# Vision transformer block: token embedding, recurrent scan, attention, MLP and ternary layer

A Trainium2 kernel in raw Bass, and a series of changes to it. Each change is traced through the code, then its result is given.

The kernel embeds 512 patch rows as four tiles of 128 rows, summing patch products and a position product in PSUM banks 0 to 3, and ACT copies the sums into `h`. A sixteen-step tanh scan, attention over 32 images, a GELU MLP and a Hadamard-rotated ternary layer with quantised activations follow. Most matrix products use an fp32r high part, which ACT usually writes, and a low part that DVE or Pool gets by subtraction, and the PE adds three partial products. SBUF is short, so spaces such as `hb2_space`, `o_hi_space` and `o_lo_space` are carved into several views used at different times. Each engine runs its own stream in a block, and named semaphores order every hand-over between engines.

## The inputs

The reference program's inputs, by name, type and shape:

~~~text
x: float32 [32, 3, 64, 64]
L0_tok_W: float32 [256, 768]
L0_tok_b: float32 [256]
L0_tok_pos_emb: float32 [16, 256]
L0_attn_Wg: float32 [256, 1]
L0_attn_bg: float32 [1]
L0_attn_Wq: float32 [256, 256]
L0_attn_Wk: float32 [256, 16]
L0_attn_Wv: float32 [256, 16]
L0_attn_Wo: float32 [256, 256]
L0_attn_A: float32 [256, 256]
L0_attn_Wb: float32 [256, 256]
L0_attn_Wc: float32 [256, 256]
L0_attn_Dp: float32 [256]
L0_attn_W1: float32 [256, 1024]
L0_attn_b1: float32 [1024]
L0_attn_W2: float32 [1024, 256]
L0_attn_b2: float32 [256]
L0_attn_ln1_w: float32 [256]
L0_attn_ln1_b: float32 [256]
L0_attn_ln2_w: float32 [256]
L0_attn_ln2_b: float32 [256]
L0_attn_skip_gate: float32 [1]
L0_ffn_weight: float32 [256, 256]
~~~

## The kernel

This version passes the check below. Parts that the changes do not touch are left out, as marked.

~~~python
from contextlib import ExitStack
import numpy as np
import concourse.bass as bass
from concourse import mybir
F32 = mybir.dt.float32
F32R = mybir.dt.float32r
ALU = mybir.AluOpType
ACT = mybir.ActivationFunctionType
AX = mybir.AxisListType
P = 128
B = 32
NP = 4
T = NP * NP
PS = 16
CH = 3
D = 256
C = D // P
H = 16
HD = D // H
HPC = P // HD
R = B * T
NT = R // P
TPT = T // NT
KT = CH * PS * PS // P
F = 4 * D
FJ = F // P
TOPK = T // 4
EPS = 1e-5
ROUND = 1.5 * 2.0 ** 23
QMAX, QMIN = 7.0, -8.0
NW = 8
# ... lines 32 to 44 left out
def vit_block(nc, x, tok_W, tok_b, tok_pos, Wg, bg, Wq, Wk, Wv, Wo, A, Wb, Wc, Dp, W1, b1, W2, b2,
              ln1_w, ln1_b, ln2_w, ln2_b, skip_gate, ffn_w, consts, row_sel, out):
    with ExitStack() as ctx:
        def sb(name, shape, dt=F32):
            return ctx.enter_context(nc.sbuf_tensor(name, shape, dt))
        def sem(name):
            return ctx.enter_context(nc.semaphore(name))
        cst = sb("cst", [P, 2 * P + 2 * HPC + T * T + C * D])
        o = P
        ident = cst[:, 0:P]
        mask_k = cst[:, o:o + HPC]
        mask_v = cst[:, o + HPC:o + 2 * HPC]
        o += 2 * HPC
        spread = cst[:, o:o + P]
        o += P
        earlier = cst[:, o:o + T * T]
        hadamard = cst[:, o + T * T:]
        sel = sb("sel", [T + 1, R])
        posb = sb("posb", [T + 1, D])
        a_in = sb("a_in", [P, C, D])
        AT = sb("AT", [P, C, D])
        def carve(tensor, *shapes):
            at, views = 0, []
            for shape in shapes:
                size = int(np.prod(shape))
                names = " ".join("abcd"[:len(shape)])
                views.append(tensor[:, at:at + size].rearrange(f"p ({names}) -> p {names}",
                                                               **dict(zip("abcd", shape))))
                at += size
            return views
        early = sb("early", [P, CH * (PS * NP * PS + C * PS * PS)])
        x_in, w_in = carve(early, (CH, PS * NP * PS), (CH, C, PS * PS))
        kblk, dw, db = carve(early, (B, HPC, T), (D,), (D,))
        early_r = sb("early_r", [P, 2 * KT * (R + D)], F32R)
        xT_hi, xT_lo, tokWT_hi, tokWT_lo = carve(early_r, (KT, R), (KT, R), (KT, D), (KT, D))
        g_hi, g_lo, hid_hi, hid_lo, ternT_hi, ternT_lo, quantT, g2_lo_b = carve(
# ... lines 81 to 83 left out
        vblk = [carve(t, (B // 2, HPC, HD))[0] for t in (proj_in, early)]
        def halves(name, chunks, cols):
            return sb(name + "_hi", [P, chunks, cols], F32R), sb(name + "_lo", [P, chunks, cols], F32R)
        proj_r = sb("proj_r", [P, 4 * C * D + 4 * C * P], F32R)
# ... lines 88 to 97 left out
        def hidden(p, part, j):
            if p == 0:
                return (g_hi, g_lo)[part][:, j]
            if part == 0:
                return g2_hi[:, j]
            return g2_lo_a[:, j] if j < FJ // 2 else g2_lo_b[:, j - FJ // 2]
# ... lines 104 to 109 left out
        ln2b = sb("ln2b", [P, C])
        b1c = sb("b1c", [P, FJ])
        wg_row = sb("wg_row", [P, D])
        b2_row = sb("b2_row", [P, D])
        dp_row = sb("dp_row", [P, D])
        l1w_row = sb("l1w_row", [P, D])
        l1b_row = sb("l1b_row", [P, D])
        bg_col = sb("bg_col", [P, 1])
        sg_col = sb("sg_col", [P, 1])
        fw_in = sb("fw_in", [P, C, D])
        neg_half = sb("neg_half", [P, NT])
        h = sb("h", [P, NT, D])
        hb2_space = sb("hb2_space", [P, NT * D])
        (hb2,), (gt, eq, junk) = carve(hb2_space, (NT, D)), carve(hb2_space, (T, T), (T, T), (D,))
        gt, eq = gt[0:B], eq[0:B]
        _, v_masked = carve(hb2_space, (2 * D,), (HPC, NT, HD))
        base2 = hb2
        xhat = sb("xhat", [P, NT, D])
        skip = xhat
        x2 = sb("x2", [P, NT, D])
        hc = x2
        xn_space = sb("xn_space", [P, C * R])
        xn, = carve(xn_space, (C, R))
        krep = xn_space[:, 0:R]
        vT = xn_space[0:HD, R:2 * R]
        xn2, = carve(xn_space, (2, C, D))
        xn_hi_space = sb("xn_hi_space", [P, C * R], F32R)
        xn_lo_space = sb("xn_lo_space", [P, C * R], F32R)
        (xn_hi,), (xn_lo,) = carve(xn_hi_space, (C, R)), carve(xn_lo_space, (C, R))
        (xn2_hi,), (xn2_lo,) = carve(xn_hi_space, (2, C, D)), carve(xn_lo_space, (2, C, D))
        q_space = sb("q_space", [P, B * C * T])
        (qT,), (x2hat,), (o_rows,) = carve(q_space, (B, C, T)), carve(q_space, (NT, D)), carve(q_space, (NT, D))
        pT = sb("pT", [P, B * C * T])
        f_rows, = carve(pT, (NT, D))
        tern, = carve(pT, (C, D))
        prob_space = sb("prob_space", [P, B * C * T])
        (prob,), (head_rows,), (quant,) = [carve(prob_space, shape) for shape in ((2, 32, T), (2, 512), (NT, D))]
        wpos, wneg = carve(prob_space, (C, D), (C, D))
        o_hi_space = sb("o_hi_space", [P, C * R], F32R)
        o_lo_space = sb("o_lo_space", [P, C * R], F32R)
        (oT_hi,), (oT_lo,) = carve(o_hi_space, (C, R)), carve(o_lo_space, (C, R))
        (h2T_hi,), (h2T_lo,) = carve(o_hi_space, (NT, C, P)), carve(o_lo_space, (NT, C, P))
        stats = sb("stats", [P, NT, 6])
        mv = sb("mv", [P, NT, 2])
        var = sb("var", [P, NT])
        rstd = sb("rstd", [P, NT])
        hid = sb("hid", [P, C, R])
        v_sd = sb("v_sd", [P, B, HD])
        smax = sb("smax", [P, 2, 32])
        ssum = sb("ssum", [P, 2, 32])
        srec = sb("srec", [P, 2, 32])
        sc_rows = sb("sc_rows", [P, NT])
        sc = sb("sc", [B, T])
        rank = sb("rank", [B, T])
# ... lines 164 to 171 left out
        bank = [ctx.enter_context(nc.psum_tensor(f"bank{i}", [P, 512], F32)) for i in range(8)]
        def scan_bank(m, par):
            return bank[2 * m + par]
# ... lines 175 to 194 left out
        k_done, krep_ready, kblk_ready = sem("k_done"), sem("krep_ready"), sem("kblk_ready")
        v_done, vT_ready, vsd_done, vsd_ready = sem("v_done"), sem("vT_ready"), sem("vsd_done"), sem("vsd_ready")
        vblk_act, vblk_dve, o_rows_done, o_rows_ready = sem("vblk_act"), sem("vblk_dve"), sem("o_rows_done"), sem("o_rows_ready")
        q0_done, q1_done, q0_ready, q1_ready = sem("q0_done"), sem("q1_done"), sem("q0_ready"), sem("q1_ready")
        s_done, s_shifted = sem("s_done"), sem("s_shifted")
        exp_done, prob_ready, pT_done, pT_ready = sem("exp_done"), sem("prob_ready"), sem("pT_done"), sem("pT_ready")
        o_done, o_hi, o_lo = sem("o_done"), sem("o_hi"), sem("o_lo")
        mask_ready, skip_ready, hc_ready, hb2_ready = sem("mask_ready"), sem("skip_ready"), sem("hc_ready"), sem("hb2_ready")
        y_done, x2_ready, base2_ready, var2, rstd2 = sem("y_done"), sem("x2_ready"), sem("base2_ready"), sem("var2"), sem("rstd2")
        x2hat_ready, x2hat_T, xn2_c0, xn2_c1, xn2_split = (
            sem("x2hat_ready"), sem("x2hat_T"), sem("xn2_c0"), sem("xn2_c1"), sem("xn2_split"))
        up_done, gelu_done, g_even, g_odd, down_done = (
            sem("up_done"), sem("gelu_done"), sem("g_even"), sem("g_odd"), sem("down_done"))
        var3, rstd3, h2_ready, h2_T, h2T_hi_s, h2T_lo_s = (
            sem("var3"), sem("rstd3"), sem("h2_ready"), sem("h2_T"), sem("h2T_hi_s"), sem("h2T_lo_s"))
        had_done, quant_ready, quant_T, quantT_ready = sem("had_done"), sem("quant_ready"), sem("quant_T"), sem("quantT_ready")
        wsc_ready = sem("wsc_ready")
        tern_ready, tern_T, ternT_hi_s, ternT_split = sem("tern_ready"), sem("tern_T"), sem("ternT_hi_s"), sem("ternT_split")
        fin_done, var4, rstd4, out_ready = sem("fin_done"), sem("var4"), sem("rstd4"), sem("out_ready")
        dve_done = sem("dve_done")
        pool_done = sem("pool_done")
        block = ctx.enter_context(nc.Block())
        units = [(c, part) for c in range(CH) for part in ("w", 0, 1)]
        def unit_bank(u):
            return bank[4 + u % 4]
        def pair_cols(p):
            return slice(p * 2 * P, (p + 1) * 2 * P)
        def tile_cols(t):
            return slice(t * P, (t + 1) * P)
        down_bank = [bank[7], bank[4], bank[5], bank[6]]
        def norm1_bank(p, c):
            return bank[(6, 4)[p] + c]
        def norm2_bank(p, c):
            return bank[6] if c == 0 else (bank[7], bank[5])[p]
        def group_patches(engine, c, part):
            half = PS // 2
            src = x_in[:, c].rearrange("p (r j q) -> p j r q", r=PS, j=NP)[:, :, part * half:(part + 1) * half]
            dst = x_by_patch[:, c, part].rearrange("p j (r q) -> p j r q", r=half)
            return engine.tensor_copy(dst, src)
        @block.sync
        def _(sp):
# ... lines 236 to 242 left out
            for dst, src in ((ln1w, ln1_w), (ln1b, ln1_b), (ln2w, ln2_w), (ln2b, ln2_b)):
                sp.dma_start(dst[:], src.rearrange("(a p) -> p a", p=P), allow_slow_non_contiguous=True).then_inc(ld_ln, 16)
            sp.dma_start(wk_in[:], Wk.rearrange("(a p) n -> p a n", p=P)).then_inc(ld_wkv, 16)
            sp.dma_start(wv_in[:], Wv.rearrange("(a p) n -> p a n", p=P)).then_inc(ld_wkv, 16)
# ... lines 247 to 256 left out
            sp.dma_start(w1_in[:], W1.rearrange("(a p) n -> p a n", p=P)).then_inc(ld_w1, 16)
            sp.dma_start(b1c[:], b1.rearrange("(a p) -> p a", p=P), allow_slow_non_contiguous=True).then_inc(ld_w1, 16)
            sp.dma_start(w2_in[:], W2.rearrange("(a p) n -> p a n", p=P)).then_inc(ld_w2, 16)
            for t in range(NT):
# ... lines 261 to 264 left out
        def _(pe):
            def tr(dst, src, identity=None):
                return nc.tensor.transpose(dst, src, ident if identity is None else identity)
            def product(dst, lhs, rhs, first=True, last=True, check=False, parts=((0, 0), (1, 0), (0, 1))):
                passes = [(i, a, b) for a, b in parts for i in range(len(lhs))
                          if lhs[i][a] is not None and rhs[i][b] is not None]
                for n, (i, a, b) in enumerate(passes):
                    ins = nc.tensor.matmul(dst, lhs[i][a], rhs[i][b], start=first and n == 0,
                                           stop=last and n == len(passes) - 1, skip_group_check=check)
                return ins
            rhs_hi_part, rhs_lo_part = ((0, 0), (1, 0)), ((0, 1),)
            def unit_transposes(u):
                c, part = units[u]
                if u >= 4:
                    pe.wait_ge(unit_lo, u - 3)
                dst = unit_bank(u)
                if part == "w":
                    pe.wait_ge(ld_w[c], 16)
                    for hf in range(2):
                        for a in range(C):
                            k = hf * C + a
                            ins = tr(dst[:, k * P:(k + 1) * P], w_in[:, c, a, hf * P:(hf + 1) * P])
                else:
                    pe.wait_ge((x_grouped_dve, x_grouped_pool)[part], c + 1)
                    for j in range(NP):
                        ins = tr(dst[:, j * P:(j + 1) * P], x_by_patch[:, c, part, j])
                ins.then_inc(unit_T, 1)
            def patch_product(k, p):
                c, part = k // 2, k % 2
                pe.wait_ge(unit_lo, 3 * c + part + 2)
                for t in (2 * p, 2 * p + 1):
                    ins = product(bank[t][:, 0:D], [(xT_hi[:, k, tile_cols(t)], xT_lo[:, k, tile_cols(t)])],
                                  [(tokWT_hi[:, k], tokWT_lo[:, k])], first=False, last=(k == KT - 1))
                    if k == KT - 1:
                        ins.then_inc(tok_done, 1)
            pe.wait_ge(ld_sel, 48)
            for t in range(NT):
                nc.tensor.matmul(bank[t][:, 0:D], sel[:, tile_cols(t)], posb[:, :], start=True, stop=False)
            pe.wait_ge(ld_ident, 16)
            for u in (0, 1, 2, 3):
                unit_transposes(u)
            patch_product(0, 0)
            unit_transposes(4)
            patch_product(1, 0)
            patch_product(0, 1)
            unit_transposes(5)
            patch_product(2, 0)
            unit_transposes(6)
            patch_product(3, 0)
            unit_transposes(7)
            pe.wait_ge(ld_a, 16)
            unit_transposes(8)
            patch_product(1, 1)
            patch_product(4, 0)
            pe.wait_ge(unit_lo, 6)
            for k in range(C):
                for a in range(C):
                    ins = tr(bank[5][:, (2 * k + a) * P:(2 * k + a + 1) * P], a_in[:, a, k * P:(k + 1) * P])
            ins.then_inc(a_T, 1)
            patch_product(5, 0)
            for k in range(2, KT):
                patch_product(k, 1)
            def norm1_transposes(p):
# ... lines 328 to 337 left out
            norm1_transposes(0)
            def scan_inputs(p, par, parts, first, last):
                for m in range(C):
                    rhs = [tuple(v[:, k, pair_cols(p)].rearrange("q (u e b) -> q u e b", e=2, b=B)[:, :, par, :]
                                 for v in (xn_hi, xn_lo)) for k in range(C)]
                    lhs = [(wb_hi[:, k, m * P:(m + 1) * P], wb_lo[:, k, m * P:(m + 1) * P]) for k in range(C)]
                    ins = product(scan_bank(m, par)[:, p * P:(p + 1) * P], lhs, rhs, first=first, last=last, check=True,
                                  parts=parts)
                return ins
# ... lines 347 to 353 left out
            for par in range(2):
                scan_inputs(0, par, rhs_lo_part, False, False).then_inc(pre_done, 1)
            norm1_transposes(1)
            def scan_step(t):
                dst = [scan_bank(m, t % 2)[:, t // 2 * B:(t // 2 + 1) * B] for m in range(C)]
                for k, state in ((0, state_m0), (1, state_m1)):
                    pe.wait_ge(state, t)
                    for m in range(C):
                        ins = nc.tensor.matmul(dst[m], AT[:, k, m * P:(m + 1) * P], hid[:, k, (t - 1) * B:t * B],
                                               start=False, stop=(k == 1), skip_group_check=True)
                        if k == 1:
                            ins.then_inc((step_m0, step_m1)[m], 1)
            xn_pairs = [(xn_hi[:, k], xn_lo[:, k]) for k in range(C)]
            def project(dst, lhs, done):
                product(dst[:, :], lhs, xn_pairs).then_inc(done, 1)
            def queries(m, done):
                project(bank[6 + m], [(wq_hi[:, k, m * P:(m + 1) * P], wq_lo[:, k, m * P:(m + 1) * P])
                                      for k in range(C)], done)
# ... lines 372 to 406 left out
            nc.tensor.matmul(bank[4][:, :], spread, v_masked.rearrange("p e t d -> p (e t d)"),
                             start=True, stop=True).then_inc(vsd_done, 1)
            pe.wait_ge(tern_ready, 1)
            for k in range(C):
# ... lines 411 to 413 left out
            def probs_to_keys(n):
                pe.wait_ge(prob_ready, n + 1)
                for i in range(4):
                    ins = tr(bank[6 + n][:, i * P:(i + 1) * P],
                             prob[:, n, i * 8:i * 8 + 8, :].rearrange("p h s -> p (h s)"))
                ins.then_inc(pT_done, 1)
            def attend(n):
                pe.wait_ge(pT_ready, n + 1)
                pe.wait_ge((vblk_act, vblk_dve)[n], HPC)
                for b in range(16 * n, 16 * n + 16):
                    i, q = b % 16 // 4, b % 4
                    ins = nc.tensor.matmul(bank[6 + n][32 * q:32 * q + 32, i * P:(i + 1) * P], pT[:, b * 32:(b + 1) * 32],
                                           vblk[n][:, b % 16].rearrange("p h d -> p (h d)"), start=True, stop=True)
                ins.then_inc(o_rows_done, 1)
            def heads_to_features(n):
                pe.wait_ge(o_rows_ready, n + 1)
                for i in range(4):
                    ins = tr(bank[6 + n][:, i * P:(i + 1) * P], head_rows[:, n, i * P:(i + 1) * P])
                ins.then_inc(o_done, 1)
            def mix_dst(t):
                return bank[4 + t // 2][:, (t % 2) * D:(t % 2 + 1) * D]
            def mix_states(t):
                if t < 2:
                    pe.wait_ge(vsd_ready, 1)
                else:
                    pe.wait_ge(ternT_split, 1)
                pe.wait_ge(hid_split, t + 1)
                pe.wait_ge(wco_split, 1)
                product(mix_dst(t), [(hid_hi[:, k, tile_cols(t)], hid_lo[:, k, tile_cols(t)]) for k in range(C)],
                        [(wc_hi[:, k], wc_lo[:, k]) for k in range(C)], first=(t % 2 == 0), last=False, check=True)
            def mix_heads(t):
                pe.wait_ge(wco_split, 2)
                pe.wait_ge(o_lo, 2)
                product(mix_dst(t), [(oT_hi[:, k, tile_cols(t)], oT_lo[:, k, tile_cols(t)]) for k in range(C)],
                        [(wo_hi[:, k], wo_lo[:, k]) for k in range(C)], first=False, last=True, check=True).then_inc(y_done, 1)
            mix_states(0)
            scan_step(8)
# ... lines 451 to 467 left out
            def norm2_transposes(p):
                pe.wait_ge(x2hat_ready, 2 * p + 2)
                if p == 0:
                    pe.wait_ge(o_lo, 2)
                else:
                    pe.wait_ge(x2_ready, NT)
                    pe.wait_ge(xn2_c0, 2)
                for t in range(2):
                    for c in range(C):
                        ins = tr(norm2_bank(p, c)[:, t * P:(t + 1) * P], x2hat[:, 2 * p + t, c * P:(c + 1) * P])
                ins.then_inc(x2hat_T, 1)
            def up(p, j, parts=rhs_hi_part + rhs_lo_part):
                n = p * FJ + j
                if parts[0] == (0, 0):
                    if n == 0:
                        pe.wait_ge(state_m0, T)
                        pe.wait_ge(state_m1, T)
                        pe.wait_ge(w1_hi_ready, 3)
                        pe.wait_ge(w1_lo_ready, 1)
                    if n >= 4:
                        pe.wait_ge(gelu_done, n - 3)
                    if j == 0:
                        pe.wait_ge(xn2_c0, 2 * p + 1)
                        pe.wait_ge(xn2_c1, 2 * p + 1)
                if parts[-1] == (0, 1):
                    pe.wait_ge(xn2_split, p + 1)
                ins = product(bank[j % 4][:, (j // 4) * D:(j // 4 + 1) * D],
                              [(w1_hi[:, k, j * P:(j + 1) * P], w1_lo[:, k, j * P:(j + 1) * P]) for k in range(C)],
                              [(xn2_hi[:, p, k], xn2_lo[:, p, k]) for k in range(C)],
                              first=(parts[0] == (0, 0)), last=(parts[-1] == (0, 1)), parts=parts)
                if parts[-1] == (0, 1):
                    ins.then_inc(up_done, 1)
            def down(t):
                p, i = t // 2, t % 2
                pe.wait_ge(w2_hi_ready, 3)
                pe.wait_ge(w2_lo_ready, 3)
                if t == 0:
                    pe.wait_ge(xn2_c1, 2)
                elif t == 1:
                    pe.wait_ge(x2_ready, 2)
                elif t == 2:
                    pe.wait_ge(xn2_c1, 4)
                else:
                    pe.wait_ge(xn2_c0, 4)
                pe.wait_ge(base2_ready, t + 1)
                nc.tensor.matmul(down_bank[t][:, 0:D], ident, base2[:, t], start=True, stop=False)
                for j in range(FJ):
                    pe.wait_ge((g_even, g_odd)[j % 2], p * FJ // 2 + j // 2 + 1)
                    ins = product(down_bank[t][:, 0:D], [tuple(hidden(p, part, j)[:, i * P:(i + 1) * P] for part in (0, 1))],
                                  [(w2_hi[:, j], w2_lo[:, j])], first=False, last=(j == FJ - 1))
                ins.then_inc(down_done, 1)
            def tail_transposes(t):
                pe.wait_ge(h2_ready, t + 1)
                for c in range(C):
                    ins = tr(down_bank[t][:, c * P:(c + 1) * P], h2[:, t, c * P:(c + 1) * P])
                ins.then_inc(h2_T, 1)
            def rotate(t):
                pe.wait_ge(had_ready, 1)
                pe.wait_ge(h2T_lo_s, t + 1)
                product(down_bank[t][:, 0:D], [(h2T_hi[:, t, k], h2T_lo[:, t, k]) for k in range(C)],
                        [(had[:, k], None) for k in range(C)]).then_inc(had_done, 1)
            def quant_transposes(t):
                pe.wait_ge(quant_ready, t + 1)
                for c in range(C):
                    ins = tr(down_bank[t][:, c * P:(c + 1) * P], quant[:, t, c * P:(c + 1) * P])
                ins.then_inc(quant_T, 1)
            def ternary(t):
                pe.wait_ge(quantT_ready, t + 1)
                product(down_bank[t][:, 0:D], [(quantT[:, t, k], None) for k in range(C)],
                        [(ternT_hi[:, k], ternT_lo[:, k]) for k in range(C)]).then_inc(fin_done, 1)
# ... lines 538 to 577 left out
        def _(act):
            def unit_views(u):
                c, part = units[u]
                if part == "w":
                    dst = [v[:, 2 * c:2 * c + 2].rearrange("p k n -> p (k n)") for v in (tokWT_hi, tokWT_lo)]
                    return unit_bank(u)[:, :], *dst
                src = unit_bank(u)[:, :].rearrange("p (j b i) -> p j i b", j=NP, i=NP)
                return src, *[v[:, 2 * c + part].rearrange("p (i j b) -> p j i b", i=NP, j=NP) for v in (xT_hi, xT_lo)]
            for u in range(len(units)):
                act.wait_ge(unit_T, u + 1)
                src, hi, _lo = unit_views(u)
                nc.scalar.copy(hi, src).then_inc(unit_hi, 1)
            act.wait_ge(a_T, 1)
            nc.scalar.copy(AT[:].rearrange("p k n -> p (k n)"), bank[5][:, :]).then_inc(a_ready, 1)
            def token_rows(t):
                act.wait_ge(tok_done, t + 1)
                nc.scalar.copy(h[:, t], bank[t][:, 0:D]).then_inc(h_ready, 1)
            def weights_hi(load, n, pairs, done):
                act.wait_ge(load, n)
                for dst, src in pairs:
                    ins = nc.scalar.copy(dst, src)
                ins.then_inc(done, 1)
            token_rows(0)
            token_rows(1)
            weights_hi(ld_wb, 16, [(wb_hi[:], wb_in[:])], wb_hi_ready)
# ... lines 603 to 606 left out
            token_rows(3)
            act.wait_ge(ld_ln, 64)
            def norm1(p):
                act.wait_ge(xhat_T, p + 1)
                for dst in (xn_hi, xn):
                    nc.scalar.activation(dst[:, 0, pair_cols(p)], norm1_bank(p, 0)[:, 0:2 * P], ACT.Identity,
                                         scale=ln1w[:, 0:1], bias=ln1b[:, 0:1]).then_inc(xn_c0, 1)
            def tanh_step(t):
                for m, (step, state) in enumerate(((step_m0, state_m0), (step_m1, state_m1))):
                    if t == 0:
                        act.wait_ge(pre_done, 1)
                    else:
                        act.wait_ge(step, t)
                    nc.scalar.activation(hid[:, m, t * B:(t + 1) * B], scan_bank(m, t % 2)[:, t // 2 * B:(t // 2 + 1) * B],
                                         ACT.Tanh).then_inc(state, 1)
            def copy_after(ready, n, dst, src, done):
                act.wait_ge(ready, n)
                nc.scalar.copy(dst, src).then_inc(done, 1)
            def states_hi(t):
                act.wait_ge(state_m0, TPT * (t + 1))
                act.wait_ge(state_m1, TPT * (t + 1))
                nc.scalar.copy(hid_hi[:, :, tile_cols(t)], hid[:, :, tile_cols(t)]).then_inc(hid_hi_ready, 1)
            def exp_half(n):
                act.wait_ge(s_shifted, n + 1)
                v = prob[:, n].rearrange("p h s -> p (h s)")
                nc.scalar.activation(v, v, ACT.Exp).then_inc(exp_done, 1)
# ... lines 633 to 662 left out
            exp_half(1)
            act.wait_ge(vsd_ready, 1)
            act.wait_ge(wb_split, 1)
            act.wait_ge(wq_split, 1)
            act.wait_ge(wco_split, 2)
            for e in range(HPC):
                nc.scalar.activation(vblk[0][:, :, e], v_sd[:, 0:B // 2], ACT.Copy,
                                     scale=mask_v[:, e:e + 1]).then_inc(vblk_act, 1)
                if e == HPC // 2 - 1:
                    tanh_step(8)
            weights_hi(ld_w1, 32, [(w1_hi[:, 1, F // 2:], w1_in[:, 1, F // 2:])], w1_hi_ready)
            copy_after(pT_done, 1, pT[:, 0:512], bank[6][:, :], pT_ready)
            tanh_step(9)
            copy_after(pT_done, 2, pT[:, 512:1024], bank[7][:, :], pT_ready)
            weights_hi(ld_w2, 16, [(w2_hi[:, 0:4], w2_in[:, 0:4])], w2_hi_ready)
            tanh_step(10)
            copy_after(o_rows_done, 1, head_rows[:, 0], bank[6][:, :], o_rows_ready)
            def heads_hi(n):
                act.wait_ge(o_done, n + 1)
                for c in range(C):
                    ins = nc.scalar.copy(
                        oT_hi[:, c].rearrange("p (t b) -> p b t", b=B)[:, 16 * n:16 * n + 16],
                        bank[6 + n][:, :].rearrange("p (b c t) -> p b c t", c=C, t=T)[:, :, c])
                ins.then_inc(o_hi, 1)
            heads_hi(0)
            tanh_step(11)
            states_hi(2)
            copy_after(o_rows_done, 2, head_rows[:, 1], bank[7][:, :], o_rows_ready)
            heads_hi(1)
            tanh_step(12)
            weights_hi(ld_w2, 16, [(w2_hi[:, 4:6], w2_in[:, 4:6])], w2_hi_ready)
            tanh_step(13)
            weights_hi(ld_w2, 16, [(w2_hi[:, 6:8], w2_in[:, 6:8])], w2_hi_ready)
            tanh_step(14)
            def norm2(p):
                act.wait_ge(x2hat_T, p + 1)
                for dst in (xn2_hi, xn2):
                    nc.scalar.activation(dst[:, p, 0], norm2_bank(p, 0)[:, 0:2 * P], ACT.Identity,
                                         scale=ln2w[:, 0:1], bias=ln2b[:, 0:1]).then_inc(xn2_c0, 1)
            def gelu(p, j):
                n = p * FJ + j
                act.wait_ge(up_done, n + 1)
                if n >= FJ:
                    act.wait_ge((g_even, g_odd)[j % 2], j // 2 + 1)
                for dst in (g[:, j], hidden(p, 0, j)):
                    ins = nc.scalar.activation(dst, bank[j % 4][:, (j // 4) * D:(j // 4 + 1) * D], ACT.Gelu,
                                               bias=b1c[:, j:j + 1])
                ins.then_inc(gelu_done, 1)
            def tail_hi(t):
                act.wait_ge(h2_T, t + 1)
                nc.scalar.copy(h2T_hi[:, t].rearrange("p k n -> p (k n)"), down_bank[t][:, 0:D]).then_inc(h2T_hi_s, 1)
            def quant_copy(t):
                act.wait_ge(quant_T, t + 1)
                nc.scalar.activation(quantT[:, t].rearrange("p k n -> p (k n)"), down_bank[t][:, 0:D], ACT.Copy,
                                     bias=-ROUND).then_inc(quantT_ready, 1)
# ... lines 718 to 738 left out
        def _(dve):
            count = [0]
            def step(ins):
                ins.then_inc(dve_done, 1)
                count[0] += 1
                return count[0]
            def after(n):
                dve.wait_ge(dve_done, n)
            def lo_part(dst, full, hi):
                return nc.vector.tensor_tensor(dst, full, hi.bitcast(F32), ALU.subtract)
            dve.wait_ge(ld_x[0], 16)
            group_patches(nc.vector, 0, 0).then_inc(x_grouped_dve, 1)
            for u in range(len(units)):
                c, part = units[u]
                if part == 0 and c + 1 < CH:
                    dve.wait_ge(ld_x[c + 1], 16)
                    group_patches(nc.vector, c + 1, 0).then_inc(x_grouped_dve, 1)
                dve.wait_ge(unit_hi, u + 1)
                if part == "w":
                    hi, lo = [v[:, 2 * c:2 * c + 2].rearrange("p k n -> p (k n)") for v in (tokWT_hi, tokWT_lo)]
                    src = unit_bank(u)[:, :]
                else:
                    src = unit_bank(u)[:, :].rearrange("p (j b i) -> p j i b", j=NP, i=NP)
                    hi, lo = [v[:, 2 * c + part].rearrange("p (i j b) -> p j i b", i=NP, j=NP) for v in (xT_hi, xT_lo)]
                lo_part(lo, src, hi).then_inc(unit_lo, 1)
                if u == 3:
                    dve.wait_ge(ld_fw, 16)
                    after(step(nc.vector.tensor_reduce(wsc[:, 0], fw_in[:], AX.X, ALU.add, apply_absolute_value=True)))
                    after(step(nc.vector.tensor_scalar(wsc[:, 0], wsc[:, 0], 1.0 / D, 1e-5, ALU.mult, ALU.max)))
                    nc.vector.tensor_scalar(wsc[:, 1], wsc[:, 0], 0.5, None, ALU.mult)
                    nc.vector.tensor_scalar(wsc[:, 2], wsc[:, 0], -0.5, None, ALU.mult).then_inc(wsc_ready, 1)
            def moments(rows, t):
                after(step(nc.vector.bn_stats(stats[:, t], rows)))
                return step(nc.vector.bn_aggr(mv[:, t], stats[:, t]))
            def norm1_moments(p):
                for t in (2 * p, 2 * p + 1):
                    dve.wait_ge(h_ready, t + 1)
                    n = moments(h[:, t], t)
                after(n)
                nc.vector.tensor_scalar(var[:, 2 * p:2 * p + 2], mv[:, 2 * p:2 * p + 2, 1], EPS, None,
                                        ALU.add).then_inc(var1, 1)
            def norm1_rows(p):
                dve.wait_ge(rstd1, p + 1)
                for t in (2 * p, 2 * p + 1):
                    nc.vector.tensor_scalar(xhat[:, t], h[:, t], mv[:, t, 0:1], rstd[:, t:t + 1],
                                            ALU.subtract, ALU.mult).then_inc(xhat_ready, 1)
            def norm1_features(p):
# ... lines 786 to 791 left out
                dve.wait_ge(xn_c1, 2 * p + 2)
                lo_part(xn_lo[:, :, pair_cols(p)], xn[:, :, pair_cols(p)], xn_hi[:, :, pair_cols(p)]).then_inc(xn_split, 1)
            norm1_moments(0)
            norm1_rows(0)
# ... lines 796 to 836 left out
            def split_states(t):
                dve.wait_ge(hid_hi_ready, t + 1)
                lo_part(hid_lo[:, :, tile_cols(t)], hid[:, :, tile_cols(t)], hid_hi[:, :, tile_cols(t)]).then_inc(hid_split, 1)
            def shift(n):
                dve.wait_ge(s_done, n + 1)
                dve.wait_ge(tern_ready, 1)
                s = bank[6 + n][:, :].rearrange("p (h s) -> p h s", s=T)
                after(step(nc.vector.tensor_reduce(smax[:, n], s, AX.X, ALU.max)))
                nc.vector.tensor_tensor(prob[:, n], s, smax[:, n].unsqueeze(2).to_broadcast([P, 32, T]),
                                        ALU.subtract).then_inc(s_shifted, 1)
            def normalise(n):
                dve.wait_ge(exp_done, n + 1)
                after(step(nc.vector.tensor_reduce(ssum[:, n], prob[:, n], AX.X, ALU.add)))
                after(step(nc.vector.reciprocal(srec[:, n], ssum[:, n])))
                nc.vector.tensor_tensor(prob[:, n], prob[:, n], srec[:, n].unsqueeze(2).to_broadcast([P, 32, T]),
                                        ALU.mult).then_inc(prob_ready, 1)
            def block_values_last():
                dve.wait_ge(vsd_ready, 1)
                dve.wait_ge(s_done, 1)
                for e in range(HPC):
                    nc.vector.tensor_scalar(vblk[1][:, :, e], v_sd[:, B // 2:B], mask_v[:, e:e + 1],
                                            None, ALU.mult).then_inc(vblk_dve, 1)
            split_states(0)
            shift(0)
# ... lines 861 to 868 left out
            def heads_lo(n):
                dve.wait_ge(o_hi, n + 1)
                for c in range(C):
                    ins = lo_part(oT_lo[:, c].rearrange("p (t b) -> p b t", b=B)[:, 16 * n:16 * n + 16],
                                  bank[6 + n][:, :].rearrange("p (b c t) -> p b c t", c=C, t=T)[:, :, c],
                                  oT_hi[:, c].rearrange("p (t b) -> p b t", b=B)[:, 16 * n:16 * n + 16])
                ins.then_inc(o_lo, 1)
            def residual(t):
                dve.wait_ge(skip_ready, t + 1)
                dve.wait_ge(hc_ready, t + 1)
                return step(nc.vector.scalar_tensor_tensor(skip[:, t], skip[:, t], m_rows[:, t:t + 1], hc[:, t],
                                                           ALU.mult, ALU.add))
# ... lines 881 to 897 left out
            def norm2(p):
                dve.wait_ge(rstd2, p + 1)
                for t in (2 * p, 2 * p + 1):
                    nc.vector.tensor_scalar(x2hat[:, t], x2[:, t], mv[:, t, 0:1], rstd[:, t:t + 1],
                                            ALU.subtract, ALU.mult).then_inc(x2hat_ready, 1)
            def split_norm2(p):
                dve.wait_ge(x2hat_T, p + 1)
                for dst in (xn2_hi, xn2):
                    nc.vector.tensor_scalar(dst[:, p, 1], norm2_bank(p, 1)[:, 0:2 * P], ln2w[:, 1:2], ln2b[:, 1:2],
                                            ALU.mult, ALU.add).then_inc(xn2_c1, 1)
                dve.wait_ge(xn2_c0, 2 * p + 2)
                dve.wait_ge(xn2_c1, 2 * p + 2)
                lo_part(xn2_lo[:, p], xn2[:, p], xn2_hi[:, p]).then_inc(xn2_split, 1)
            def split_gelu(p, j):
                dve.wait_ge(gelu_done, p * FJ + j + 1)
                lo_part(hidden(p, 1, j), g[:, j], hidden(p, 0, j)).then_inc(g_even, 1)
            def tail_norm_a(t):
                dve.wait_ge(down_done, t + 1)
                after(moments(down_bank[t][:, 0:D], t))
                nc.vector.tensor_scalar(var[:, t:t + 1], mv[:, t, 1:2], EPS, None, ALU.add).then_inc(var3, 1)
            def tail_norm_b(t):
                dve.wait_ge(rstd3, t + 1)
                nc.vector.tensor_scalar(h2[:, t], down_bank[t][:, 0:D], mv[:, t, 0:1], rstd[:, t:t + 1],
                                        ALU.subtract, ALU.mult).then_inc(h2_ready, 1)
            def tail_lo(t):
                dve.wait_ge(h2T_hi_s, t + 1)
                lo_part(h2T_lo[:, t].rearrange("p k n -> p (k n)"), down_bank[t][:, 0:D],
                        h2T_hi[:, t].rearrange("p k n -> p (k n)")).then_inc(h2T_lo_s, 1)
# ... lines 926 to 935 left out
            def last_norm_a(t):
                dve.wait_ge(fin_done, t + 1)
                after(step(nc.vector.scalar_tensor_tensor(f_rows[:, t], down_bank[t][:, 0:D], qscale[:, t:t + 1],
                                                          h2[:, t], ALU.mult, ALU.add)))
                after(moments(f_rows[:, t], t))
                nc.vector.tensor_scalar(var[:, t:t + 1], mv[:, t, 1:2], EPS, None, ALU.add).then_inc(var4, 1)
            def last_norm_b(t):
                dve.wait_ge(rstd4, t + 1)
                nc.vector.tensor_scalar(o_rows[:, t], f_rows[:, t], mv[:, t, 0:1], rstd[:, t:t + 1],
                                        ALU.subtract, ALU.mult).then_inc(out_ready, 1)
# ... lines 946 to 985 left out
        def _(pool):
            count = [0]
            def step(ins):
                ins.then_inc(pool_done, 1)
                count[0] += 1
                return count[0]
            def after(n):
                pool.wait_ge(pool_done, n)
            def lo_part(hi_ready, n, full, hi, lo, done):
                pool.wait_ge(hi_ready, n)
                nc.gpsimd.tensor_tensor(lo, full, hi.bitcast(F32), ALU.subtract).then_inc(done, 1)
            def inverse_root(t, n, ready, value, done):
                pool.wait_ge(ready, value)
                nc.gpsimd.tensor_tensor(rstd[:, t:t + n], var[:, t:t + n], neg_half[:, 0:n], ALU.pow).then_inc(done, 1)
            nc.gpsimd.dma_start(posb[0:T, :], tok_pos).then_inc(ld_sel, 16)
            nc.gpsimd.dma_start(posb[T:T + 1, :], tok_b.rearrange("(a d) -> a d", a=1)).then_inc(ld_sel, 16)
            nc.gpsimd.dma_start(sel[:], row_sel).then_inc(ld_sel, 16)
            n_half = step(nc.gpsimd.memset(neg_half[:, :], -0.5))
            for c in range(CH):
                pool.wait_ge(ld_x[c], 16)
                group_patches(nc.gpsimd, c, 1).then_inc(x_grouped_pool, 1)
            pool.wait_ge(wsc_ready, 1)
            for a in range(C):
                step(nc.gpsimd.tensor_scalar(wpos[:, a], fw_in[:, a], wsc[:, 1, a:a + 1], wsc[:, 0, a:a + 1],
# ... lines 1010 to 1035 left out
            for t in range(NT):
                nc.gpsimd.tensor_scalar(hc[:, t], h[:, t], c_rows[:, t:t + 1], None, ALU.mult).then_inc(hc_ready, 1)
            pool.wait_ge(vsd_done, 1)
            for t in range(NT):
                n_hb2 = step(nc.gpsimd.tensor_tensor(hb2[:, t], h[:, t], b2_row[:, :], ALU.add))
            pool.wait_ge(w1_hi_ready, 3)
            nc.gpsimd.tensor_tensor(w1_lo[:], w1_in[:], w1_hi[:].bitcast(F32), ALU.subtract).then_inc(w1_lo_ready, 1)
            pool.wait_ge(ld_cst, 16)
            nc.gpsimd.tensor_copy(had[:].rearrange("p k n -> p (k n)"), hadamard).then_inc(had_ready, 1)
            def weights_down_lo(j):
                pool.wait_ge(w2_hi_ready, j // 2)
                nc.gpsimd.tensor_tensor(w2_lo[:, j:j + 2], w2_in[:, j:j + 2], w2_hi[:, j:j + 2].bitcast(F32),
                                        ALU.subtract).then_inc(w2_lo_ready, 1)
            def base(t):
                pool.wait_ge(x2_ready, t + 1)
                nc.gpsimd.tensor_tensor(base2[:, t], x2[:, t], hb2[:, t], ALU.add).then_inc(base2_ready, 1)
            def split_gelu(p, j):
                pool.wait_ge(gelu_done, p * FJ + j + 1)
                nc.gpsimd.tensor_tensor(hidden(p, 1, j), g[:, j], hidden(p, 0, j).bitcast(F32),
                                        ALU.subtract).then_inc(g_odd, 1)
# ... lines 1056 to 1082 left out
_INS = ['x', 'L0_tok_W', 'L0_tok_b', 'L0_tok_pos_emb', 'L0_attn_Wg', 'L0_attn_bg', 'L0_attn_Wq', 'L0_attn_Wk',
# ... lines 1084 to 1086 left out
def kernel(**inputs):
# ... lines 1088 to 1095 left out
    for name, value in given:
        a = _np.ascontiguousarray(value)
        arrays[f"in_{name}_dram"] = a
        args.append(nc.dram_tensor(f"in_{name}_dram", a.shape, _mybir.dt.from_np(a.dtype), kind="ExternalInput").ap())
    args.append(nc.dram_tensor("out_0_dram", (B, T, D), F32, kind="ExternalOutput").ap())
# ... lines 1101 to 1104 left out
~~~

## The check

Each version is built for the chip and then run in the instruction-level simulator with its race detector on. The run must end, and the outputs must be finite and agree with the reference within bounds. A version can fail by a data race (a PSUM bank conflict among them), a semaphore race, a deadlock, NaN or inf, wrong values, a read of memory that it has not written, or a refusal by the build. The simulator fills memory that was never written with NaN and refuses most reads of bytes that still belong to an earlier tile.

## Change 1, to the kernel above

~~~diff
--- before.py
+++ after.py
@@ -482,7 +482,7 @@
                     if n == 0:
                         pe.wait_ge(state_m0, T)
                         pe.wait_ge(state_m1, T)
-                        pe.wait_ge(w1_hi_ready, 3)
+                        pe.wait_ge(w1_hi_ready, 2)
                         pe.wait_ge(w1_lo_ready, 1)
                     if n >= 4:
                         pe.wait_ge(gelu_done, n - 3)
@@ -497,7 +497,7 @@
                               first=(parts[0] == (0, 0)), last=(parts[-1] == (0, 1)), parts=parts)
                 if parts[-1] == (0, 1):
                     ins.then_inc(up_done, 1)
-            def down(t):
+            def down(t, chunks=range(FJ)):
                 p, i = t // 2, t % 2
                 pe.wait_ge(w2_hi_ready, 3)
                 pe.wait_ge(w2_lo_ready, 3)
@@ -509,13 +509,15 @@
                     pe.wait_ge(xn2_c1, 4)
                 else:
                     pe.wait_ge(xn2_c0, 4)
-                pe.wait_ge(base2_ready, t + 1)
-                nc.tensor.matmul(down_bank[t][:, 0:D], ident, base2[:, t], start=True, stop=False)
-                for j in range(FJ):
+                if chunks[0] == 0:
+                    pe.wait_ge(base2_ready, t + 1)
+                    nc.tensor.matmul(down_bank[t][:, 0:D], ident, base2[:, t], start=True, stop=False)
+                for j in chunks:
                     pe.wait_ge((g_even, g_odd)[j % 2], p * FJ // 2 + j // 2 + 1)
                     ins = product(down_bank[t][:, 0:D], [tuple(hidden(p, part, j)[:, i * P:(i + 1) * P] for part in (0, 1))],
                                   [(w2_hi[:, j], w2_lo[:, j])], first=False, last=(j == FJ - 1))
-                ins.then_inc(down_done, 1)
+                if chunks[-1] == FJ - 1:
+                    ins.then_inc(down_done, 1)
             def tail_transposes(t):
                 pe.wait_ge(h2_ready, t + 1)
                 for c in range(C):
~~~

The first up call now waits for w1_hi_ready at 2 instead of 3, and down takes a chunks argument that gates its base2 matmul and its down_done increment. Two things are to be checked: whether all four copies into w1_hi are ordered before the first read of w1_hi in up, and whether every row tile still gets one base2 matmul, all FJ chunks and one down_done increment.

ACT fills `w1_hi` through `weights_hi`, with one `w1_hi_ready` increment per call. Pool has `pool.wait_ge(w1_hi_ready, 3)` in front of the subtraction that writes all of `w1_lo` and raises `w1_lo_ready` by 1. In `up`, the lowered wait is followed at once by `pe.wait_ge(w1_lo_ready, 1)`, and both stand before `product`. `w1_lo_ready` is 1 only after Pool has seen `w1_hi_ready` at 3, so the four copies have finished when the PE first reads `w1_hi`. The order now runs through Pool.

The kernel's `down` took `t` alone and the diff edits no call, so each call uses `chunks=range(FJ)`. `FJ` is 1024 / 128 = 8, hence `chunks[0]` is 0 and `chunks[-1]` is 7, which equals `FJ - 1`. Both new conditions hold in every call. A call issues one `start=True` matmul of `base2[:, t]`, then 8 chunks of three matmuls with the stop at `j` = 7, then one `down_done` increment, the step by which the waits `down_done, t + 1` count.

Verdict: it passes the check.

Result: the version passed the check.

## Change 2, to the kernel above

~~~diff
--- before.py
+++ after.py
@@ -122,6 +122,7 @@
         hb2_space = sb("hb2_space", [P, NT * D])
         (hb2,), (gt, eq, junk) = carve(hb2_space, (NT, D)), carve(hb2_space, (T, T), (T, T), (D,))
         gt, eq = gt[0:B], eq[0:B]
+        sel, posb = [v[0:T + 1] for v in carve(hb2_space, (R,), (D,))]
         _, v_masked = carve(hb2_space, (2 * D,), (HPC, NT, HD))
         base2 = hb2
         xhat = sb("xhat", [P, NT, D])
@@ -148,6 +149,7 @@
         o_hi_space = sb("o_hi_space", [P, C * R], F32R)
         o_lo_space = sb("o_lo_space", [P, C * R], F32R)
         (oT_hi,), (oT_lo,) = carve(o_hi_space, (C, R)), carve(o_lo_space, (C, R))
+        sel_hi, (posb_hi, posb_lo) = o_hi_space[0:T + 1, 0:R], [v[0:T + 1] for v in carve(o_lo_space, (D,), (D,))]
         (h2T_hi,), (h2T_lo,) = carve(o_hi_space, (NT, C, P)), carve(o_lo_space, (NT, C, P))
         stats = sb("stats", [P, NT, 6])
         mv = sb("mv", [P, NT, 2])
@@ -208,7 +210,7 @@
         var3, rstd3, h2_ready, h2_T, h2T_hi_s, h2T_lo_s = (
             sem("var3"), sem("rstd3"), sem("h2_ready"), sem("h2_T"), sem("h2T_hi_s"), sem("h2T_lo_s"))
         had_done, quant_ready, quant_T, quantT_ready = sem("had_done"), sem("quant_ready"), sem("quant_T"), sem("quantT_ready")
-        wsc_ready = sem("wsc_ready")
+        wsc_ready, posb_hi_ready, posb_split = sem("wsc_ready"), sem("posb_hi_ready"), sem("posb_split")
         tern_ready, tern_T, ternT_hi_s, ternT_split = sem("tern_ready"), sem("tern_T"), sem("ternT_hi_s"), sem("ternT_split")
         fin_done, var4, rstd4, out_ready = sem("fin_done"), sem("var4"), sem("rstd4"), sem("out_ready")
         dve_done = sem("dve_done")
@@ -294,12 +296,9 @@
                 pe.wait_ge(unit_lo, 3 * c + part + 2)
                 for t in (2 * p, 2 * p + 1):
                     ins = product(bank[t][:, 0:D], [(xT_hi[:, k, tile_cols(t)], xT_lo[:, k, tile_cols(t)])],
-                                  [(tokWT_hi[:, k], tokWT_lo[:, k])], first=False, last=(k == KT - 1))
+                                  [(tokWT_hi[:, k], tokWT_lo[:, k])], first=(k == 0), last=(k == KT - 1))
                     if k == KT - 1:
                         ins.then_inc(tok_done, 1)
-            pe.wait_ge(ld_sel, 48)
-            for t in range(NT):
-                nc.tensor.matmul(bank[t][:, 0:D], sel[:, tile_cols(t)], posb[:, :], start=True, stop=False)
             pe.wait_ge(ld_ident, 16)
             for u in (0, 1, 2, 3):
                 unit_transposes(u)
@@ -308,6 +307,9 @@
             patch_product(1, 0)
             patch_product(0, 1)
             unit_transposes(5)
+            pe.wait_ge(posb_split, 1)
+            for t in range(NT):
+                product(bank[t][:, 0:D], [(sel_hi[:, tile_cols(t)], None)], [(posb_hi, posb_lo)], first=False, last=False)
             patch_product(2, 0)
             unit_transposes(6)
             patch_product(3, 0)
@@ -587,6 +589,10 @@
                 act.wait_ge(unit_T, u + 1)
                 src, hi, _lo = unit_views(u)
                 nc.scalar.copy(hi, src).then_inc(unit_hi, 1)
+                if u == 3:
+                    act.wait_ge(ld_sel, 48)
+                    nc.scalar.copy(posb_hi, posb)
+                    nc.scalar.copy(sel_hi, sel).then_inc(posb_hi_ready, 1)
             act.wait_ge(a_T, 1)
             nc.scalar.copy(AT[:].rearrange("p k n -> p (k n)"), bank[5][:, :]).then_inc(a_ready, 1)
             def token_rows(t):
@@ -762,6 +768,8 @@
                     hi, lo = [v[:, 2 * c + part].rearrange("p (i j b) -> p j i b", i=NP, j=NP) for v in (xT_hi, xT_lo)]
                 lo_part(lo, src, hi).then_inc(unit_lo, 1)
                 if u == 3:
+                    dve.wait_ge(posb_hi_ready, 1)
+                    lo_part(posb_lo, posb, posb_hi).then_inc(posb_split, 1)
                     dve.wait_ge(ld_fw, 16)
                     after(step(nc.vector.tensor_reduce(wsc[:, 0], fw_in[:], AX.X, ALU.add, apply_absolute_value=True)))
                     after(step(nc.vector.tensor_scalar(wsc[:, 0], wsc[:, 0], 1.0 / D, 1e-5, ALU.mult, ALU.max)))
~~~

sel and posb become views of hb2_space, and their product, now from sel_hi, posb_hi and posb_lo, joins banks 0 to 3 after the first patch products. Two things are to be checked: whether every later write to hb2_space is ordered after the reads of sel and posb, and whether each bank's accumulation starts exactly once, before the position product adds to it.

`sel` takes columns 0 to 511 of `hb2_space` and `posb` columns 512 to 767. ACT copies both after `act.wait_ge(ld_sel, 48)`, three loads of 16, and raises `posb_hi_ready` on the second copy of its strict FIFO queue. DVE waits for that, reads `posb` and raises `posb_split`. Pool passes `pool.wait_ge(wsc_ready, 1)` only after DVE's later work in the same `u == 3` block. After their unit loops DVE and ACT wait on `h_ready` and `tok_done`, which rest on PE sums issued behind `pe.wait_ge(posb_split, 1)`. Up to these points the streams are printed whole; later writes to `hb2_space`, `hb2` among them, follow the reads.

`product` sets start only on pass 0 with `first`, now `(k == 0)`. `patch_product(0, 0)` starts banks 0 and 1, and `patch_product(0, 1)` banks 2 and 3, once each. Both precede the position product, and the Trainium skill's TensorE page says MATMULs complete in program order. Its two passes per bank, `first=False`, add to set bits. The stop comes at `k` = 5.

Verdict: it passes the check.

Result: the version passed the check.

## Change 3, on top of change 2

~~~diff
--- before.py
+++ after.py
@@ -59,8 +59,6 @@
         o += P
         earlier = cst[:, o:o + T * T]
         hadamard = cst[:, o + T * T:]
-        sel = sb("sel", [T + 1, R])
-        posb = sb("posb", [T + 1, D])
         a_in = sb("a_in", [P, C, D])
         AT = sb("AT", [P, C, D])
         def carve(tensor, *shapes):
@@ -307,9 +305,6 @@
             patch_product(1, 0)
             patch_product(0, 1)
             unit_transposes(5)
-            pe.wait_ge(posb_split, 1)
-            for t in range(NT):
-                product(bank[t][:, 0:D], [(sel_hi[:, tile_cols(t)], None)], [(posb_hi, posb_lo)], first=False, last=False)
             patch_product(2, 0)
             unit_transposes(6)
             patch_product(3, 0)
~~~

The separate sel and posb allocations are removed, and so are the PE's posb_split wait and its four products of sel_hi with posb_hi and posb_lo. Two things are to be checked: whether the sums that token_rows copies into h still contain tok_pos and tok_b, and whether every remaining use of sel and posb resolves to the hb2_space views.

`posb` holds sixteen rows of `tok_pos` and one row of `tok_b`. ACT and DVE still split it into `posb_hi` and `posb_lo`, but the removed loop was the step that multiplied these by `sel_hi` into banks 0 to 3. Bank `t` now receives `patch_product` for `k` = 0 to 5: the start at `k` = 0, three passes each, 18 matmuls of `xT` with `tokWT`, and the stop with `tok_done` at `k` = 5. `token_rows(t)` waits for that increment and copies the 256 columns into `h[:, t]`. The sums therefore contain neither `tok_pos` nor `tok_b`.

The uses of the names are Pool's three loads, ACT's two copies and DVE's `lo_part`. All stand in engine functions that run after the `carve(hb2_space, (R,), (D,))` line, so they resolve to the views. The PE's wait left together with its loop, so nothing stalls.

The incomplete `h` goes into `norm1_moments`, into `hc`, and through `hb2` into `base2`. The results stay finite, but the output disagrees with the reference.

Verdict: it gives wrong values.

Result: the version gave wrong values.

~~~text
output 0 (32, 16, 256): relative error 8.557e-01 (under 2e-2 is asked for); farthest at (26, 0, 195): -2.5365219116210938 for 1.5662517547607422
~~~

## Change 4, to the kernel above

~~~diff
--- before.py
+++ after.py
@@ -679,6 +679,7 @@
             copy_after(o_rows_done, 1, head_rows[:, 0], bank[6][:, :], o_rows_ready)
             def heads_hi(n):
                 act.wait_ge(o_done, n + 1)
+                act.wait_ge(vsd_done, 1)
                 for c in range(C):
                     ins = nc.scalar.copy(
                         oT_hi[:, c].rearrange("p (t b) -> p b t", b=B)[:, 16 * n:16 * n + 16],
~~~

heads_hi now also waits for vsd_done to reach 1, after its wait on o_done and before it copies bank 6 + n into oT_hi. Two things are to be checked: whether the PE can raise vsd_done without anything ACT issues after this wait, and whether vsd_done keeps a value of at least 1 at both heads_hi calls, with Pool's wait on it unaffected.

`vsd_done` is raised by the PE's matmul of `spread` with `v_masked`. In the PE function this matmul stands above the definitions of `probs_to_keys`, `attend` and `heads_to_features`, so every call of these is issued after it. The wait just before the new one, `act.wait_ge(o_done, n + 1)`, is met by `heads_to_features`, whose last transpose raises `o_done`. The Trainium skill's TensorE page makes a transpose a MATMUL and says that MATMULs complete in program order. When `o_done` has reached 1, the `spread` matmul has therefore completed and `vsd_done` stands at 1. ACT needs to issue nothing further for it, and no circle can form.

The matmul adds 1 to `vsd_done`, and `wait_ge` compares without taking anything away. `heads_hi(0)` passes with the value at 1, and `heads_hi(1)`, later on the same ACT stream, finds at least that value. Pool's `pool.wait_ge(vsd_done, 1)` in front of the `hb2` additions compares with the same threshold, so a second waiting engine leaves it its value. The copies into `oT_hi` run in the same order.

Verdict: it passes the check.

Result: the version passed the check.
